# A change to a kernel

A Trainium2 kernel in raw Bass. Each change is traced through the code before it is run; then its result is given, and at the end why.

## The inputs

The reference program's inputs, by name, type and shape:

~~~text
x: float32 [64, 64, 512]
itok_B_0_6: int32 [64]
itok_B_1_198: int32 [64]
cond_1: float32 [64, 1]
itok_B_0_7: int32 [64]
L0_cond_W: float32 [512, 512]
L0_cond_A: float32 [8, 16, 512]
L0_cond_Bm: float32 [8, 512, 16]
L0_cond_scalings: float32 [8]
L1_cond_weights: float32 [200, 64, 64]
L2_cond_Wq: float32 [512, 512]
L2_cond_Wk: float32 [512, 512]
L2_cond_Wv: float32 [512, 512]
L2_cond_Wo: float32 [512, 512]
L3_cond_weights: float32 [8, 64, 64]
~~~

## The kernel

This version passes the check below.

~~~python
import math
from contextlib import ExitStack
import concourse.bass as bass
from concourse import mybir
F32 = mybir.dt.float32
F32R = mybir.dt.float32r
I32 = mybir.dt.int32
ALU = mybir.AluOpType
ACT = mybir.ActivationFunctionType
AX = mybir.AxisListType
P = 128
SEQS, S, D = 64, 64, 512
NC = D // P
TILES = 2
PT = TILES * P
PAIRS = SEQS * S // PT
PSEQ = PT // S
SEQT = P // S
HEADS, HD = 16, 32
HP = HEADS // 2
ADAPTERS, RANK = 8, 16
MASKED = -1.0e30
BETA_MAX = 4.0
BANK = 512
NW = 5
W0, WQ, WK, WV, WO = range(NW)
LOADED = (W0, WK, WQ, WV, WO)
STAGES = 3
def cond_resid_kernel(nc, x, idx0, idx1, cond, idx3, W, A, Bm, scal, w1, Wq, Wk, Wv, Wo, w3, out):
    weights = {W0: W, WQ: Wq, WK: Wk, WV: Wv, WO: Wo}
    x_v = x.rearrange("(i t b) s d -> i (b s) t d", t=TILES, b=SEQT)
    out_v = out.rearrange("(i t b) s d -> i (b s) t d", t=TILES, b=SEQT)
    b_parts = nc.dram_tensor("b_parts", [2, ADAPTERS * RANK, D], F32, kind="Internal").ap()
    with ExitStack() as ctx:
        def sb(name, shape, dt=F32):
            return ctx.enter_context(nc.sbuf_tensor(name, shape, dt))
        def sem(name):
            return ctx.enter_context(nc.semaphore(name))
        ctx.enter_context(nc.allow_non_contiguous_dma(reason="a few small tables are loaded once"))
        ident = sb("ident", [P, P])
        mask = sb("mask", [P, S])
        block_mask = sb("block_mask", [P, P])
        idx0_row = sb("idx0_row", [1, SEQS], I32)
        idx0_all = sb("idx0_all", [P, SEQS], I32)
        idx0_f = sb("idx0_f", [P, SEQS])
        scal_all = sb("scal_all", [P, ADAPTERS])
        scal_of = sb("scal_of", [P, ADAPTERS, SEQS])
        scal_sum = sb("scal_sum", [P, SEQS])
        own_rows = sb("own_rows", [PSEQ * RANK, PSEQ])
        scal_rows = sb("scal_rows", [PSEQ * RANK, PAIRS, PSEQ])
        idx1_row = sb("idx1_row", [1, SEQS], I32)
        idx3_row = sb("idx3_row", [1, SEQS], I32)
        cond_all = sb("cond_all", [P, SEQS])
        beta = sb("beta", [P, PAIRS * TILES])
        w_hi = sb("w_hi", [P, NW, NC, D], F32R)
        w_lo = sb("w_lo", [P, NW, NC, D], F32R)
        a_all = sb("a_all", [P, NC, 2, P], F32R)
        b_hi = sb("b_hi", [P, D], F32R)
        b_lo = sb("b_lo", [P, D], F32R)
        x_in = sb("x_in", [P, TILES, D])
        xT_hi = sb("xT_hi", [P, NC, PT], F32R)
        xT_lo = sb("xT_lo", [P, NC, PT], F32R)
        a_sel = sb("a_sel", [P, NC, 2, PSEQ * RANK], F32R)
        b_sel = sb("b_sel", [3 * SEQT * RANK, TILES, D], F32R)
        xa_low = sb("xa_low", [PSEQ * RANK, PT])
        xa_sum = sb("xa_sum", [PSEQ * RANK, PT])
        xa = sb("xa", [PSEQ * RANK, PT])
        xa_hi = sb("xa_hi", [PSEQ * RANK, PT], F32R)
        xa_parts = sb("xa_parts", [3 * SEQT * RANK, TILES, P], F32R)
        x0 = sb("x0", [P, TILES, D])
        x1T = sb("x1T", [P, NC, PT])
        x1T_hi = sb("x1T_hi", [P, NC, PT], F32R)
        x1T_lo = sb("x1T_lo", [P, NC, PT], F32R)
        q_bd = sb("q_bd", [P, TILES, HP, P])
        k_bd = sb("k_bd", [P, TILES, HP, P])
        v_bd = sb("v_bd", [P, TILES, SEQT, HP, 2 * HD])
        probs = sb("probs", [P, TILES, HEADS * S])
        row_max = sb("row_max", [P, TILES, HEADS])
        row_sum = sb("row_sum", [P, TILES, HEADS])
        row_inv = sb("row_inv", [P, TILES, HEADS])
        probsT = sb("probsT", [P, TILES, HP * P])
        attnT_hi = sb("attnT_hi", [P, NC, PT], F32R)
        attnT_lo = sb("attnT_lo", [P, NC, PT], F32R)
        x2_hi = sb("x2_hi", [P, TILES, D], F32R)
        x2_lo = sb("x2_lo", [P, TILES, D], F32R)
        y = sb("y", [P, TILES, D])
        w1_in = sb("w1_in", [P, TILES, P])
        w3_in = sb("w3_in", [P, TILES, P])
        w1_bd = sb("w1_bd", [P, TILES, P])
        w3_bd = sb("w3_bd", [P, TILES, P])
        w3_hi = sb("w3_hi", [P, TILES, P], F32R)
        w3_lo = sb("w3_lo", [P, TILES, P], F32R)
        a_nat = y[:, 0, :]
        b_nat = y[:, 1, :].rearrange("p (c n) -> p c n", c=NC)
        stage = [probsT[:].rearrange("p t (c d) -> p (t c) d", d=D),
                 probs[:].rearrange("p t (c d) -> p (t c) d", d=D),
                 sb("stage2", [P, NC, D])[:]]
        banks = ctx.enter_context(nc.psum_tensor("banks", [P, 8 * BANK], F32))
        bank = [banks[:, b * BANK:(b + 1) * BANK] for b in range(8)]
        banks_23 = banks[:, 2 * BANK:4 * BANK]
        banks_56 = banks[:, 5 * BANK:7 * BANK]
        small_loaded = sem("small_loaded")
        ab_loaded = sem("ab_loaded")
        w_loaded = [sem(f"w_loaded{k}") for k in range(NW)]
        x_loaded = sem("x_loaded")
        b_parts_stored = sem("b_parts_stored")
        b_loaded = sem("b_loaded")
        w1_loaded = sem("w1_loaded")
        w3_loaded = sem("w3_loaded")
        y_stored = sem("y_stored")
        consts_step = sem("consts_step")
        w_in_zeroed = sem("w_in_zeroed")
        zeroed = sem("zeroed")
        turned = sem("turned")
        turned_hi = sem("turned_hi")
        turned_lo = sem("turned_lo")
        tables_step = sem("tables_step")
        tables_done = sem("tables_done")
        xT_mm = sem("xT_mm")
        xa_mm = sem("xa_mm")
        x0_mm = sem("x0_mm")
        x1_mm = sem("x1_mm")
        k_mm = sem("k_mm")
        q_mm = sem("q_mm")
        v_mm = sem("v_mm")
        s_mm = sem("s_mm")
        pT_mm = sem("pT_mm")
        av_mm = sem("av_mm")
        x2_mm = sem("x2_mm")
        y_mm = sem("y_mm")
        xT_hi_done = sem("xT_hi_done")
        xT_split = sem("xT_split")
        a_ready = sem("a_ready")
        xa_low_done = sem("xa_low_done")
        xa_summed = sem("xa_summed")
        xa_scaled = sem("xa_scaled")
        xa_hi_done = sem("xa_hi_done")
        xa_hi_placed = sem("xa_hi_placed")
        xa_lo_placed = sem("xa_lo_placed")
        x0_done = sem("x0_done")
        x1T_done = sem("x1T_done")
        x1_hi_done = sem("x1_hi_done")
        x1_split = sem("x1_split")
        k_placed_act = sem("k_placed_act")
        k_placed_dve = sem("k_placed_dve")
        q_placed_act = sem("q_placed_act")
        q_placed_dve = sem("q_placed_dve")
        v_placed_act = sem("v_placed_act")
        v_placed_dve = sem("v_placed_dve")
        s_masked = sem("s_masked")
        s_max = sem("s_max")
        s_less_max = sem("s_less_max")
        exp_done = sem("exp_done")
        sum_done = sem("sum_done")
        inv_done = sem("inv_done")
        probs_done = sem("probs_done")
        pT_copied_act = sem("pT_copied_act")
        pT_copied_dve = sem("pT_copied_dve")
        attn_hi_done = sem("attn_hi_done")
        attn_split = sem("attn_split")
        x2_hi_done = sem("x2_hi_done")
        x2_split = sem("x2_split")
        y_copied = sem("y_copied")
        w1_ready = sem("w1_ready")
        w3_added = sem("w3_added")
        w3_hi_done = sem("w3_hi_done")
        w3_ready = sem("w3_ready")
        SMALL_DMAS = 4
        AB_DMAS = 1 + NC
        GROUPS_BEFORE_PAIR0 = NC + 2
        GROUPS = NW * NC + 2
        def bank_of_group(g):
            return bank[3 + g % 4]
        def heads(ap):
            return ap.rearrange("p (h k) -> p h k", k=S)
        def tok(t):
            return slice(t * P, (t + 1) * P)
        def half(b):
            return slice(b * 64, (b + 1) * 64)
        def place_k(copy, r, h, b):
            row = r * 64 + h * HD
            src = banks_56[row:row + HD, :].rearrange("p (m t b s) -> p b t m s", m=NC, t=TILES, b=SEQT)[:, b]
            return copy(k_bd[b * 64 + h * HD:b * 64 + (h + 1) * HD, :, r::2, h * S:(h + 1) * S], src)
        def place_q(copy, r, b):
            src = banks_23[half(r), :].rearrange("p (m t b s) -> p b t m s", m=NC, t=TILES, b=SEQT)[:, b]
            return copy(q_bd[half(b), :, r::2, b * S:(b + 1) * S], src)
        def place_v(copy, t, b, h):
            src = bank[4 if t == 0 else 1][half(b), :].rearrange("p (m h e) -> p h m e", h=2, e=HD)[:, h]
            return copy(v_bd[half(h), t, b, :, h * HD:(h + 1) * HD], src)
        block = ctx.enter_context(nc.Block())
        @block.sync
        def _(sp):
            for counted_from_one in (y_copied, y_stored, w3_added, y_mm):
                sp.sem_inc(counted_from_one, 1)
            sp.dma_start(idx1_row[:], idx1.rearrange("(a n) -> a n", a=1)).then_inc(w1_loaded, 16)
            sp.dma_start(idx3_row[:], idx3.rearrange("(a n) -> a n", a=1)).then_inc(w3_loaded, 16)
            sp.dma_start(stage[0], W.rearrange("(c p) d -> p c d", p=P)).then_inc(w_loaded[0], 16)
            sp.dma_start(x_in[:], x_v[0]).then_inc(x_loaded, 16)
            sp.dma_start(a_nat, A.rearrange("n r d -> (n r) d")).then_inc(ab_loaded, 16)
            for c in range(NC):
                sp.dma_start(b_nat[:, c, :].rearrange("p (n r) -> p n r", r=RANK),
                             Bm[:, c * P:(c + 1) * P, :].rearrange("n p r -> p n r")).then_inc(ab_loaded, 16)
            sp.dma_start(idx0_row[:], idx0.rearrange("(a n) -> a n", a=1)).then_inc(small_loaded, 16)
            sp.dma_start(idx0_all[:], idx0.partition_broadcast(P)).then_inc(small_loaded, 16)
            sp.dma_start(cond_all[:], cond.rearrange("n a -> (n a)").partition_broadcast(P)).then_inc(small_loaded, 16)
            sp.dma_start(scal_all[:], scal.partition_broadcast(P)).then_inc(small_loaded, 16)
            for k in (1, 2):
                sp.dma_start(stage[k], weights[LOADED[k]].rearrange("(c p) d -> p c d", p=P))\
                    .then_inc(w_loaded[k], 16)
            def gather(dst, table, row, rows, arrived, i):
                for t in range(TILES):
                    for b in range(SEQT):
                        at = sp.value_load(row[0:1, bass.ds(i * PSEQ + t * SEQT + b, 1)], min_val=0, max_val=rows - 1)
                        sp.dma_start(dst[half(b), t, half(b)], table[bass.ds(at, 1), :, :].rearrange("a c e -> (a c) e"))\
                            .then_inc(arrived, 16)
            def gather_b(i):
                for t in range(TILES):
                    for b in range(SEQT):
                        at = sp.value_load(idx0_row[0:1, bass.ds(i * PSEQ + t * SEQT + b, 1)],
                                           min_val=0, max_val=ADAPTERS - 1)
                        for k, part in enumerate((0, 0, 1)):
                            row = (k * SEQT + b) * RANK
                            sp.dma_start(b_sel[row:row + RANK, t, :].bitcast(F32), b_parts[part, bass.ds(at * RANK, RANK), :])\
                                .then_inc(b_loaded, 16)
            sp.wait_ge(w_in_zeroed, 2)
            sp.wait_ge(w1_loaded, 16)
            sp.wait_ge(w3_loaded, 16)
            gather(w1_in, w1, idx1_row, w1.shape[0], w1_loaded, 0)
            sp.wait_ge(turned_lo, GROUPS_BEFORE_PAIR0)
            for part, b_part in enumerate((b_hi, b_lo)):
                sp.dma_start(b_parts[part], b_part[:].bitcast(F32)).then_inc(b_parts_stored, 16)
            sp.wait_ge(b_parts_stored, 16 * 2)
            gather_b(0)
            for k in (3, 4):
                sp.wait_ge(turned, GROUPS_BEFORE_PAIR0 + (k - 3) * NC)
                sp.dma_start(stage[k % STAGES], weights[LOADED[k]].rearrange("(c p) d -> p c d", p=P))\
                    .then_inc(w_loaded[k], 16)
            sp.wait_ge(x0_done, TILES)
            sp.dma_start(x_in[:], x_v[1]).then_inc(x_loaded, 16)
            def step(i, next_gather=True, next_x=True):
                if next_gather:
                    sp.wait_ge(w1_ready, i + 1)
                    gather(w1_in, w1, idx1_row, w1.shape[0], w1_loaded, i + 1)
                    gather_b(i + 1)
                sp.wait_ge(w3_added, 1 + i)
                gather(w3_in, w3, idx3_row, w3.shape[0], w3_loaded, i)
                if next_x:
                    sp.wait_ge(x0_done, TILES * (i + 2))
                    sp.dma_start(x_in[:], x_v[i + 2] if isinstance(i, int)
                                 else x_v[bass.ds(i + 2, 1)].rearrange("a p t d -> (a p) t d")).then_inc(x_loaded, 16)
                sp.wait_ge(y_copied, 1 + TILES * (i + 1))
                sp.dma_start(out_v[i] if isinstance(i, int)
                             else out_v[bass.ds(i, 1)].rearrange("a p t d -> (a p) t d"), y[:]).then_inc(y_stored, 16)
            with sp.Fori(0, PAIRS - 2) as i:
                step(i)
            step(PAIRS - 2, next_x=False)
            step(PAIRS - 1, next_gather=False, next_x=False)
            sp.wait_ge(y_stored, 1 + 16 * PAIRS)
        @block.tensor
        def _(pe):
            def turn(g, pieces):
                if g >= 4:
                    pe.wait_ge(turned_lo, g - 3)
                for c, piece in enumerate(pieces):
                    last = nc.tensor.transpose(bank_of_group(g)[:, c * P:(c + 1) * P], piece, ident[:])
                last.then_inc(turned, 1)
            def turn_matrix(k, g):
                pe.wait_ge(w_loaded[k], 16)
                for dc in range(NC):
                    turn(g + dc, [stage[k % STAGES][:, oc, dc * P:(dc + 1) * P] for oc in range(NC)])
            def split_products(out_ap, pairs):
                n = len(pairs)
                for k, (s_hi, s_lo, m_hi, m_lo) in enumerate(pairs):
                    nc.tensor.matmul(out_ap, s_hi, m_hi, start=(k == 0), stop=False)
                    nc.tensor.matmul(out_ap, s_hi, m_lo, start=False, stop=False)
                    last = nc.tensor.matmul(out_ap, s_lo, m_hi, start=False, stop=(k == n - 1))
                return last
            def turn_x(i):
                pe.wait_ge(x_loaded, 16 * (i + 1))
                if not (isinstance(i, int) and i == 0):
                    pe.wait_ge(y_copied, 1 + TILES * (i - 1))
                for t in range(TILES):
                    for c in range(NC):
                        last = nc.tensor.transpose(bank[t][:, c * P:(c + 1) * P],
                                                   x_in[:, t, c * P:(c + 1) * P], ident[:])
                    last.then_inc(xT_mm, 1)
            def adapters_down(i):
                pe.wait_ge(a_ready, i + 1)
                pe.wait_ge(xT_split, TILES * (i + 1))
                for c in range(NC):
                    for part in (xT_hi, xT_lo):
                        last = nc.tensor.matmul(bank[2][:, 0:PT], a_sel[:, c, :, :].rearrange("p a n -> p (a n)"),
                                                part[:, c, :], start=(c == 0 and part is xT_hi),
                                                stop=(c == NC - 1 and part is xT_lo))
                last.then_inc(xa_mm, 1)
            def layer0_dense(i):
                for t in range(TILES):
                    for c in range(NC):
                        nc.tensor.matmul(bank[3 + t][:], xT_hi[:, c, tok(t)], w_hi[:, W0, c, :],
                                         start=(c == 0), stop=False)
                        nc.tensor.matmul(bank[3 + t][:], xT_hi[:, c, tok(t)], w_lo[:, W0, c, :],
                                         start=False, stop=False)
                        nc.tensor.matmul(bank[3 + t][:], xT_lo[:, c, tok(t)], w_hi[:, W0, c, :],
                                         start=False, stop=False)
            def adapters_up(i):
                pe.wait_ge(b_loaded, 16 * 3 * PSEQ * (i + 1))
                pe.wait_ge(xa_hi_placed, i + 1)
                pe.wait_ge(xa_lo_placed, i + 1)
                for t in range(TILES):
                    nc.tensor.matmul(bank[3 + t][:], xa_parts[:, t, :], b_sel[:, t, :],
                                     start=False, stop=True).then_inc(x0_mm, 1)
            def layer1(i):
                pe.wait_ge(w1_ready, i + 1)
                for t in range(TILES):
                    pe.wait_ge(x0_done, TILES * i + t + 1)
                    for c in range(NC):
                        last = nc.tensor.matmul(bank[(7 + t) % 8][:, c * P:(c + 1) * P],
                                                x0[:, t, c * P:(c + 1) * P], w1_bd[:, t, :],
                                                start=True, stop=True)
                    last.then_inc(x1_mm, 1)
            def project_T(w, first_bank, m):
                return split_products(
                    bank[first_bank + m // 2][:, (m % 2) * PT:(m % 2 + 1) * PT],
                    [(w_hi[:, w, c, m * P:(m + 1) * P], w_lo[:, w, c, m * P:(m + 1) * P],
                      x1T_hi[:, c, :], x1T_lo[:, c, :]) for c in range(NC)])
            def keys(i, chunks):
                if chunks[0] == 0:
                    pe.wait_ge(x1_split, TILES * (i + 1))
                for m in chunks:
                    last = project_T(WK, 5, m)
                if chunks[-1] == NC - 1:
                    last.then_inc(k_mm, 1)
            def queries(i):
                pe.wait_ge(y_copied, 1 + TILES * i)
                for m in range(NC):
                    last = project_T(WQ, 2, m)
                last.then_inc(q_mm, 1)
            def values(t):
                split_products(bank[4 if t == 0 else 1][:],
                               [(x1T_hi[:, c, tok(t)], x1T_lo[:, c, tok(t)], w_hi[:, WV, c, :], w_lo[:, WV, c, :])
                                for c in range(NC)]).then_inc(v_mm, 1)
            def scores(i, t):
                if t == 0:
                    for placed in (k_placed_act, k_placed_dve, q_placed_act, q_placed_dve):
                        pe.wait_ge(placed, i + 1)
                for hp in range(HP):
                    b = (5 + 2 * t + hp // 4) % 8
                    last = nc.tensor.matmul(bank[b][:, hp % 4 * P:(hp % 4 + 1) * P], q_bd[:, t, hp, :],
                                            k_bd[:, t, hp, :], start=True, stop=True)
                last.then_inc(s_mm, 1)
            def turn_probs(i, t):
                pe.wait_ge(probs_done, TILES * i + t + 1)
                for hp in range(HP):
                    b = (5 + 2 * t + hp // 4) % 8
                    last = nc.tensor.transpose(bank[b][:, hp % 4 * P:(hp % 4 + 1) * P],
                                               probs[:, t, hp * P:(hp + 1) * P], ident[:])
                last.then_inc(pT_mm, 1)
            def attend(i, t):
                pe.wait_ge(pT_copied_act, TILES * i + t + 1)
                pe.wait_ge(pT_copied_dve, TILES * i + t + 1)
                if t == 0:
                    pe.wait_ge(v_placed_act, TILES * (i + 1))
                    pe.wait_ge(v_placed_dve, TILES * (i + 1))
                for hp in range(HP):
                    for b in range(SEQT):
                        at = hp * P + b * S
                        last = nc.tensor.matmul(
                            bank[1 + t][half(hp % 2), hp // 2 * P + b * S:hp // 2 * P + (b + 1) * S],
                            v_bd[:, t, b, hp, :], probsT[:, t, at:at + S], start=True, stop=True)
                last.then_inc(av_mm, 1)
            def turn_x1(i):
                for t in range(TILES):
                    for c in range(NC):
                        nc.tensor.matmul(bank[5 + t][:, c * P:(c + 1) * P], x1T[:, c, tok(t)], ident[:],
                                         is_transpose=True, start=(c == 0), stop=False, skip_group_check=True)
            def layer2_out(i, t):
                pe.wait_ge(attn_split, TILES * i + t + 1)
                for c in range(NC):
                    for s, m in ((attnT_hi, w_hi), (attnT_hi, w_lo), (attnT_lo, w_hi)):
                        last = nc.tensor.matmul(bank[5 + t][:], s[:, c, tok(t)], m[:, WO, c, :], start=False,
                                                stop=(c == NC - 1 and s is attnT_lo), skip_group_check=True)
                last.then_inc(x2_mm, 1)
            def layer3(i, t):
                if t == 0:
                    pe.wait_ge(w3_ready, i + 1)
                pe.wait_ge(x2_split, TILES * i + t + 1)
                split_products(bank[1 + t][:],
                               [(w3_hi[:, t, :], w3_lo[:, t, :], x2_hi[:, t, :], x2_lo[:, t, :])]).then_inc(y_mm, 1)
            def step(i, more=True):
                if more:
                    turn_x(i + 1)
                queries(i)
                values(0)
                scores(i, 0)
                if more:
                    pe.wait_ge(xT_split, TILES * (i + 2))
                scores(i, 1)
                values(1)
                if more:
                    adapters_down(i + 1)
                    pe.wait_ge(v_placed_act, TILES * i + 1)
                    pe.wait_ge(v_placed_dve, TILES * i + 1)
                    layer0_dense(i + 1)
                turn_probs(i, 0)
                turn_probs(i, 1)
                attend(i, 0)
                if more:
                    pe.wait_ge(xa_summed, i + 2)
                attend(i, 1)
                if more:
                    adapters_up(i + 1)
                turn_x1(i)
                layer2_out(i, 0)
                if more:
                    layer1(i + 1)
                layer2_out(i, 1)
                layer3(i, 0)
                if more:
                    keys(i + 1, [0, 1])
                layer3(i, 1)
                if more:
                    keys(i + 1, [2, 3])
            pe.wait_ge(consts_step, 9)
            turn_matrix(0, 0)
            pe.wait_ge(ab_loaded, 16 * AB_DMAS)
            turn(NC, [a_nat[:, c * P:(c + 1) * P] for c in range(NC)])
            turn(NC + 1, [b_nat[:, c, :] for c in range(NC)])
            turn_x(0)
            pe.wait_ge(turned_lo, GROUPS_BEFORE_PAIR0)
            adapters_down(0)
            layer0_dense(0)
            adapters_up(0)
            layer1(0)
            for k in range(1, NW):
                turn_matrix(k, GROUPS_BEFORE_PAIR0 + (k - 1) * NC)
            pe.wait_ge(turned_lo, GROUPS)
            keys(0, range(NC))
            with pe.Fori(0, PAIRS - 1) as i:
                step(i)
            step(PAIRS - 1, more=False)
        @block.scalar
        def _(act):
            def copy(dst, src):
                return nc.scalar.activation(dst, src, ACT.Copy)
            def take_hi(g, dst, view="p n -> p n"):
                act.wait_ge(turned, g + 1)
                sizes = {"c": NC} if "(" in view else {}
                copy(dst, bank_of_group(g)[:].rearrange(view, **sizes)).then_inc(turned_hi, 1)
            def x_hi(i):
                for t in range(TILES):
                    act.wait_ge(xT_mm, TILES * i + t + 1)
                    copy(xT_hi[:, :, tok(t)], bank[t][:].rearrange("p (c n) -> p c n", n=P)).then_inc(xT_hi_done, 1)
            def select_a(i):
                for n in range(PSEQ):
                    at = act.value_load(idx0_row[0:1, bass.ds(i * PSEQ + n, 1)], min_val=0, max_val=ADAPTERS - 1)
                    last = copy(a_sel[:, :, :, n * RANK:(n + 1) * RANK], a_all[:, :, :, bass.ds(at * RANK, RANK)])
                last.then_inc(a_ready, 1)
            def xa_low_part(i):
                act.wait_ge(xa_mm, i + 1)
                copy(xa_low[:], bank[2][half(1), 0:PT]).then_inc(xa_low_done, 1)
            def xa_hi_part(i):
                act.wait_ge(xa_scaled, i + 1)
                copy(xa_hi[:], xa[:]).then_inc(xa_hi_done, 1)
                act.wait_ge(xa_hi_done, i + 1)
                n = SEQT * RANK
                for t in range(TILES):
                    for part in (0, 2):
                        last = copy(xa_parts[part * n:(part + 1) * n, t, :], xa_hi[t * n:(t + 1) * n, tok(t)])
                last.then_inc(xa_hi_placed, 1)
            def x1_copy(i):
                for t in range(TILES):
                    act.wait_ge(x1_mm, TILES * i + t + 1)
                    copy(x1T[:, :, tok(t)], bank[(7 + t) % 8][:].rearrange("p (c n) -> p c n", n=P))\
                        .then_inc(x1T_done, 1)
            def place_heads(i):
                act.wait_ge(k_mm, i + 1)
                for h in range(2):
                    for b in range(SEQT):
                        last = place_k(copy, 0, h, b)
                last.then_inc(k_placed_act, 1)
            def place_queries(i):
                act.wait_ge(q_mm, i + 1)
                for b in range(SEQT):
                    last = place_q(copy, 0, b)
                last.then_inc(q_placed_act, 1)
            def place_values(i, t):
                act.wait_ge(v_mm, TILES * i + t + 1)
                for h in range(2):
                    last = place_v(copy, t, 0, h)
                last.then_inc(v_placed_act, 1)
            def exp(i, t):
                act.wait_ge(s_less_max, TILES * i + t + 1)
                nc.scalar.activation(probs[:, t, :], probs[:, t, :], ACT.Exp).then_inc(exp_done, 1)
            def x2_hi_part(i, t):
                act.wait_ge(x2_mm, TILES * i + t + 1)
                copy(x2_hi[:, t, :], bank[5 + t][:]).then_inc(x2_hi_done, 1)
            def step(i, more=True):
                place_heads(i)
                if more:
                    x_hi(i + 1)
                    select_a(i + 1)
                place_queries(i)
                place_values(i, 0)
                act.wait_ge(w3_added, 1 + i + 1)
                copy(w3_hi[:], w3_bd[:]).then_inc(w3_hi_done, 1)
                exp(i, 0)
                if more:
                    xa_low_part(i + 1)
                place_values(i, 1)
                exp(i, 1)
                if more:
                    xa_hi_part(i + 1)
                for t in range(TILES):
                    act.wait_ge(pT_mm, TILES * i + t + 1)
                    copy(probsT[:, t, 0:BANK], bank[(5 + 2 * t) % 8][:]).then_inc(pT_copied_act, 1)
                for t in range(TILES):
                    act.wait_ge(av_mm, TILES * i + t + 1)
                    copy(attnT_hi[:, :, tok(t)], bank[1 + t][:].rearrange("p (c n) -> p c n", n=P))\
                        .then_inc(attn_hi_done, 1)
                x2_hi_part(i, 0)
                if more:
                    x1_copy(i + 1)
                x2_hi_part(i, 1)
                act.wait_ge(y_stored, 1 + 16 * i)
                for t in range(TILES):
                    act.wait_ge(y_mm, 1 + TILES * i + t + 1)
                    copy(y[:, t, :], bank[1 + t][:]).then_inc(y_copied, 1)
            for c in range(NC):
                take_hi(c, w_hi[:, W0, c, :])
            take_hi(NC, a_all[:, :, 0, :], "p (c n) -> p c n")
            take_hi(NC + 1, b_hi[:])
            x_hi(0)
            act.wait_ge(turned_lo, NC + 1)
            act.wait_ge(small_loaded, 16 * SMALL_DMAS)
            select_a(0)
            xa_low_part(0)
            xa_hi_part(0)
            x1_copy(0)
            for k in range(1, NW):
                for c in range(NC):
                    take_hi(GROUPS_BEFORE_PAIR0 + (k - 1) * NC + c, w_hi[:, LOADED[k], c, :])
            act.wait_ge(zeroed, 3)
            with act.Fori(0, PAIRS - 1) as i:
                step(i)
            step(PAIRS - 1, more=False)
        @block.vector
        def _(dve):
            def copy(dst, src):
                return nc.vector.tensor_copy(dst, src)
            def rest(dst, whole, hi):
                return nc.vector.tensor_tensor(dst, whole, hi.bitcast(F32), ALU.subtract)
            def take_lo(g, dst, hi, view="p n -> p n"):
                dve.wait_ge(turned_hi, g + 1)
                sizes = {"c": NC} if "(" in view else {}
                rest(dst, bank_of_group(g)[:].rearrange(view, **sizes), hi).then_inc(turned_lo, 1)
            def x_lo(i):
                for t in range(TILES):
                    dve.wait_ge(xT_hi_done, TILES * i + t + 1)
                    rest(xT_lo[:, :, tok(t)], bank[t][:].rearrange("p (c n) -> p c n", n=P),
                         xT_hi[:, :, tok(t)]).then_inc(xT_split, 1)
            def sum_xa(i):
                dve.wait_ge(xa_low_done, i + 1)
                nc.vector.tensor_tensor(xa_sum[:], bank[2][half(0), 0:PT], xa_low[:], ALU.add).then_inc(xa_summed, 1)
            def scale_xa(i):
                dve.wait_ge(xa_summed, i + 1)
                nc.vector.tensor_tensor(
                    xa[:].rearrange("p (b s) -> p b s", s=S), xa_sum[:].rearrange("p (b s) -> p b s", s=S),
                    scal_rows[:, bass.ds(i, 1), :].rearrange("p a b -> p (a b)").unsqueeze(2)
                    .to_broadcast([PSEQ * RANK, PSEQ, S]), ALU.mult).then_inc(xa_scaled, 1)
            def xa_lo_part(i):
                dve.wait_ge(xa_hi_done, i + 1)
                n = SEQT * RANK
                for t in range(TILES):
                    rows = slice(t * n, (t + 1) * n)
                    last = rest(xa_parts[n:2 * n, t, :], xa[rows, tok(t)], xa_hi[rows, tok(t)])
                last.then_inc(xa_lo_placed, 1)
            def add_x(i):
                for t in range(TILES):
                    dve.wait_ge(x0_mm, TILES * i + t + 1)
                    nc.vector.tensor_tensor(x0[:, t, :], bank[3 + t][:], x_in[:, t, :], ALU.add)\
                        .then_inc(x0_done, 1)
            def x1_parts(i):
                for t in range(TILES):
                    dve.wait_ge(x1T_done, TILES * i + t + 1)
                    copy(x1T_hi[:, :, tok(t)], x1T[:, :, tok(t)]).then_inc(x1_hi_done, 1)
                    dve.wait_ge(x1_hi_done, TILES * i + t + 1)
                    rest(x1T_lo[:, :, tok(t)], x1T[:, :, tok(t)], x1T_hi[:, :, tok(t)]).then_inc(x1_split, 1)
            def x2_lo_part(i, t):
                dve.wait_ge(x2_hi_done, TILES * i + t + 1)
                rest(x2_lo[:, t, :], bank[5 + t][:], x2_hi[:, t, :]).then_inc(x2_split, 1)
            def place_values(i, t):
                dve.wait_ge(v_mm, TILES * i + t + 1)
                for h in range(2):
                    last = place_v(copy, t, 1, h)
                last.then_inc(v_placed_dve, 1)
            def less_max(i, t):
                dve.wait_ge(s_max, TILES * i + t + 1)
                dve.wait_ge(s_less_max, TILES * i + t)
                nc.vector.tensor_tensor(heads(probs[:, t, :]), heads(probs[:, t, :]),
                                        row_max[:, t, :].unsqueeze(2).to_broadcast([P, HEADS, S]),
                                        ALU.subtract).then_inc(s_less_max, 1)
            def mask_and_max(i, t):
                dve.wait_ge(s_mm, TILES * i + t + 1)
                for n in range(2):
                    last = nc.vector.scalar_tensor_tensor(
                        out=heads(probs[:, t, n * BANK:(n + 1) * BANK]), in0=heads(bank[(5 + 2 * t + n) % 8][:]),
                        scalar=beta[:, bass.ds(i * TILES + t, 1)],
                        in1=mask[:].unsqueeze(1).to_broadcast([P, HEADS // 2, S]), op0=ALU.mult, op1=ALU.add)
                last.then_inc(s_masked, 1)
                dve.wait_ge(s_masked, TILES * i + t + 1)
                nc.vector.tensor_reduce(row_max[:, t, :], heads(probs[:, t, :]), AX.X, ALU.max).then_inc(s_max, 1)
            def sums(i, t):
                dve.wait_ge(exp_done, TILES * i + t + 1)
                nc.vector.tensor_reduce(row_sum[:, t, :], heads(probs[:, t, :]), AX.X, ALU.add).then_inc(sum_done, 1)
                dve.wait_ge(sum_done, TILES * i + t + 1)
                nc.vector.reciprocal(row_inv[:, t, :], row_sum[:, t, :]).then_inc(inv_done, 1)
                if t == 1:
                    dve.wait_ge(inv_done, TILES * i + t + 1)
                    dve.wait_ge(probs_done, TILES * i + t)
                    nc.vector.tensor_tensor(heads(probs[:, t, :]), heads(probs[:, t, :]),
                                            row_inv[:, t, :].unsqueeze(2).to_broadcast([P, HEADS, S]),
                                            ALU.mult).then_inc(probs_done, 1)
            def step(i, more=True):
                dve.wait_ge(k_mm, i + 1)
                for h in range(2):
                    for b in range(SEQT):
                        last = place_k(copy, 1, h, b)
                last.then_inc(k_placed_dve, 1)
                if more:
                    x_lo(i + 1)
                dve.wait_ge(q_mm, i + 1)
                for b in range(SEQT):
                    last = place_q(copy, 1, b)
                last.then_inc(q_placed_dve, 1)
                place_values(i, 0)
                mask_and_max(i, 0)
                mask_and_max(i, 1)
                less_max(i, 1)
                sums(i, 0)
                place_values(i, 1)
                sums(i, 1)
                if more:
                    sum_xa(i + 1)
                    scale_xa(i + 1)
                for t in range(TILES):
                    dve.wait_ge(pT_mm, TILES * i + t + 1)
                    copy(probsT[:, t, BANK:2 * BANK], bank[(6 + 2 * t) % 8][:]).then_inc(pT_copied_dve, 1)
                if more:
                    xa_lo_part(i + 1)
                for t in range(TILES):
                    dve.wait_ge(attn_hi_done, TILES * i + t + 1)
                    rest(attnT_lo[:, :, tok(t)], bank[1 + t][:].rearrange("p (c n) -> p c n", n=P),
                         attnT_hi[:, :, tok(t)]).then_inc(attn_split, 1)
                if more:
                    add_x(i + 1)
                x2_lo_part(i, 0)
                if more:
                    x1_parts(i + 1)
                x2_lo_part(i, 1)
            dve.wait_ge(small_loaded, 16 * SMALL_DMAS)
            dve.wait_ge(consts_step, 9)
            nc.vector.tensor_copy(idx0_f[:], idx0_all[:]).then_inc(tables_step, 1)
            for b in range(SEQT):
                nc.vector.tensor_scalar(beta[half(b), :], cond_all[half(b), b::SEQT], BETA_MAX,
                                        1.0 / math.sqrt(HD), ALU.min, ALU.mult).then_inc(tables_step, 1)
            dve.wait_ge(tables_step, 1 + SEQT)
            for n in range(ADAPTERS):
                nc.vector.tensor_scalar(scal_of[:, n, :], idx0_f[:], float(n), scal_all[:, n:n + 1],
                                        ALU.is_equal, ALU.mult).then_inc(tables_step, 1)
            dve.wait_ge(tables_step, 1 + SEQT + ADAPTERS)
            nc.vector.tensor_reduce(scal_sum[:], scal_of[:].rearrange("p n q -> p q n"), AX.X, ALU.add)\
                .then_inc(tables_step, 1)
            dve.wait_ge(tables_step, 2 + SEQT + ADAPTERS)
            rows = PSEQ * RANK
            nc.vector.tensor_tensor(scal_rows[:], scal_sum[0:rows, :].rearrange("p (i b) -> p i b", b=PSEQ),
                                    own_rows[:].unsqueeze(1).to_broadcast([rows, PAIRS, PSEQ]), ALU.mult)\
                .then_inc(tables_done, 1)
            dve.wait_ge(tables_done, 1)
            for c in range(NC):
                take_lo(c, w_lo[:, W0, c, :], w_hi[:, W0, c, :])
            take_lo(NC, a_all[:, :, 1, :], a_all[:, :, 0, :], "p (c n) -> p c n")
            take_lo(NC + 1, b_lo[:], b_hi[:])
            x_lo(0)
            sum_xa(0)
            scale_xa(0)
            xa_lo_part(0)
            add_x(0)
            x1_parts(0)
            for k in range(1, NW):
                for c in range(NC):
                    w = LOADED[k]
                    take_lo(GROUPS_BEFORE_PAIR0 + (k - 1) * NC + c, w_lo[:, w, c, :], w_hi[:, w, c, :])
            dve.wait_ge(zeroed, 3)
            with dve.Fori(0, PAIRS - 1) as i:
                step(i)
            step(PAIRS - 1, more=False)
        @block.gpsimd
        def _(pool):
            def add_identity(dst, src):
                return nc.gpsimd.tensor_tensor(dst[:], src[:], ident[:].unsqueeze(1).to_broadcast([P, TILES, P]),
                                               ALU.add)
            def build_w1(i):
                if not (isinstance(i, int) and i == 0):
                    pool.wait_ge(x1_mm, TILES * i)
                pool.wait_ge(w1_loaded, 16 * (1 + PSEQ) + 16 * PSEQ * i)
                add_identity(w1_bd, w1_in).then_inc(w1_ready, 1)
            def build_w3(i):
                pool.wait_ge(y_mm, 1 + TILES * i)
                pool.wait_ge(w3_loaded, 16 * (1 + PSEQ) + 16 * PSEQ * i)
                add_identity(w3_bd, w3_in).then_inc(w3_added, 1)
            def w3_lo_part(i):
                pool.wait_ge(w3_hi_done, i + 1)
                nc.gpsimd.tensor_tensor(w3_lo[:], w3_bd[:], w3_hi[:].bitcast(F32), ALU.subtract).then_inc(w3_ready, 1)
            def with_rows(op, t, rows, done):
                nc.gpsimd.tensor_tensor(heads(probs[:, t, :]), heads(probs[:, t, :]),
                                        rows[:, t, :].unsqueeze(2).to_broadcast([P, HEADS, S]), op).then_inc(done, 1)
            def step(i, more=True):
                build_w3(i)
                if more:
                    build_w1(i + 1)
                pool.wait_ge(s_max, TILES * i + 1)
                with_rows(ALU.subtract, 0, row_max, s_less_max)
                pool.wait_ge(inv_done, TILES * i + 1)
                with_rows(ALU.mult, 0, row_inv, probs_done)
                w3_lo_part(i)
            nc.gpsimd.memset(ident[:], 0.0).then_inc(consts_step, 1)
            nc.gpsimd.memset(block_mask[:], 0.0).then_inc(consts_step, 1)
            nc.gpsimd.memset(own_rows[:], 1.0).then_inc(consts_step, 1)
            pool.wait_ge(consts_step, 3)
            nc.gpsimd.affine_select(out=ident[:], in_=ident[:], compare_op=ALU.not_equal, fill=1.0, base=0,
                                    pattern=[[-1, P]], channel_multiplier=1).then_inc(consts_step, 1)
            nc.gpsimd.affine_select(out=block_mask[:], in_=block_mask[:], compare_op=ALU.is_ge, fill=MASKED, base=0,
                                    pattern=[[-1, P]], channel_multiplier=1).then_inc(consts_step, 1)
            nc.gpsimd.affine_select(out=own_rows[:], in_=own_rows[:], compare_op=ALU.is_ge, fill=0.0, base=0,
                                    pattern=[[-RANK, PSEQ]], channel_multiplier=1).then_inc(consts_step, 1)
            pool.wait_ge(consts_step, 6)
            nc.gpsimd.affine_select(out=own_rows[:], in_=own_rows[:], compare_op=ALU.is_ge, fill=0.0, base=RANK - 1,
                                    pattern=[[RANK, PSEQ]], channel_multiplier=-1).then_inc(consts_step, 1)
            pool.wait_ge(consts_step, 7)
            for b in range(SEQT):
                nc.gpsimd.tensor_copy(mask[half(b), :], block_mask[half(b), half(b)]).then_inc(consts_step, 1)
                pool.wait_ge(consts_step, 8 + b)
            nc.gpsimd.memset(w1_in[:], 0.0).then_inc(w_in_zeroed, 1)
            nc.gpsimd.memset(w3_in[:], 0.0).then_inc(w_in_zeroed, 1)
            for blocks in (k_bd, q_bd, v_bd):
                nc.gpsimd.memset(blocks[:], 0.0).then_inc(zeroed, 1)
            build_w1(0)
            with pool.Fori(0, PAIRS - 1) as i:
                step(i)
            step(PAIRS - 1, more=False)
_INS = ['x', 'itok_B_0_6', 'itok_B_1_198', 'cond_1', 'itok_B_0_7', 'L0_cond_W', 'L0_cond_A', 'L0_cond_Bm',
        'L0_cond_scalings', 'L1_cond_weights', 'L2_cond_Wq', 'L2_cond_Wk', 'L2_cond_Wv', 'L2_cond_Wo',
        'L3_cond_weights']
_OUTS = [((64, 64, 512), 'float32')]
def kernel(**inputs):
    import numpy as _np
    import concourse.bacc as _bacc
    from concourse import mybir as _mybir
    from concourse.bass_utils import run_bass_kernel_spmd as _run
    nc = _bacc.Bacc("TRN2", target_bir_lowering=False, num_devices=1)
    arrays, args = {}, []
    for name in _INS:
        a = _np.ascontiguousarray(inputs[name])
        arrays[f"in_{name}_dram"] = a
        args.append(nc.dram_tensor(f"in_{name}_dram", a.shape, _mybir.dt.from_np(a.dtype), kind="ExternalInput").ap())
    for i, (shape, dtype) in enumerate(_OUTS):
        dt = _mybir.dt.from_np(_np.dtype(dtype))
        args.append(nc.dram_tensor(f"out_{i}_dram", shape, dt, kind="ExternalOutput").ap())
    cond_resid_kernel(nc, *args)
    r = _run(nc, [arrays], core_ids=[0])
    got = tuple(r.results[0][f"out_{i}_dram"] for i in range(len(_OUTS)))
    return got[0]
~~~

## The check

Each version is built for the chip and then run in the instruction-level simulator with its race detector on. The run must end, and the outputs must be finite and agree with the reference within bounds. A version can fail by a data race, a semaphore race, a deadlock, NaN or inf, wrong values, a read of memory that it has not written, or a refusal by the build. The simulator fills memory that was never written with NaN and refuses most reads of bytes that still belong to an earlier tile.

## Change 1, to the kernel above

~~~diff
--- before.py
+++ after.py
@@ -207,54 +207,60 @@
             for k in (1, 2):
                 sp.dma_start(stage[k], weights[LOADED[k]].rearrange("(c p) d -> p c d", p=P))\
                     .then_inc(w_loaded[k], 16)
-            def gather(dst, table, row, rows, arrived, i):
-                for t in range(TILES):
-                    for b in range(SEQT):
-                        at = sp.value_load(row[0:1, bass.ds(i * PSEQ + t * SEQT + b, 1)], min_val=0, max_val=rows - 1)
-                        sp.dma_start(dst[half(b), t, half(b)], table[bass.ds(at, 1), :, :].rearrange("a c e -> (a c) e"))\
-                            .then_inc(arrived, 16)
-            def gather_b(i):
-                for t in range(TILES):
-                    for b in range(SEQT):
-                        at = sp.value_load(idx0_row[0:1, bass.ds(i * PSEQ + t * SEQT + b, 1)],
-                                           min_val=0, max_val=ADAPTERS - 1)
-                        for k, part in enumerate((0, 0, 1)):
-                            row = (k * SEQT + b) * RANK
-                            sp.dma_start(b_sel[row:row + RANK, t, :].bitcast(F32), b_parts[part, bass.ds(at * RANK, RANK), :])\
-                                .then_inc(b_loaded, 16)
+            def pair_indices(row, rows, i):
+                return [sp.value_load(row[0:1, bass.ds(i * PSEQ + n, 1)], min_val=0, max_val=rows - 1)
+                        for n in range(PSEQ)]
+            def gather(dst, table, at, arrived):
+                for n in range(PSEQ):
+                    t, b = divmod(n, SEQT)
+                    sp.dma_start(dst[half(b), t, half(b)], table[bass.ds(at[n], 1), :, :].rearrange("a c e -> (a c) e"))\
+                        .then_inc(arrived, 16)
+            def gather_b(at):
+                for n in range(PSEQ):
+                    t, b = divmod(n, SEQT)
+                    for k, part in enumerate((0, 0, 1)):
+                        row = (k * SEQT + b) * RANK
+                        sp.dma_start(b_sel[row:row + RANK, t, :].bitcast(F32),
+                                     b_parts[part, bass.ds(at[n] * RANK, RANK), :]).then_inc(b_loaded, 16)
             sp.wait_ge(w_in_zeroed, 2)
             sp.wait_ge(w1_loaded, 16)
             sp.wait_ge(w3_loaded, 16)
-            gather(w1_in, w1, idx1_row, w1.shape[0], w1_loaded, 0)
+            gather(w1_in, w1, pair_indices(idx1_row, w1.shape[0], 0), w1_loaded)
+            gather(w3_in, w3, pair_indices(idx3_row, w3.shape[0], 0), w3_loaded)
             sp.wait_ge(turned_lo, GROUPS_BEFORE_PAIR0)
             for part, b_part in enumerate((b_hi, b_lo)):
                 sp.dma_start(b_parts[part], b_part[:].bitcast(F32)).then_inc(b_parts_stored, 16)
+            sp.wait_ge(small_loaded, 16 * SMALL_DMAS)
             sp.wait_ge(b_parts_stored, 16 * 2)
-            gather_b(0)
+            gather_b(pair_indices(idx0_row, ADAPTERS, 0))
             for k in (3, 4):
                 sp.wait_ge(turned, GROUPS_BEFORE_PAIR0 + (k - 3) * NC)
                 sp.dma_start(stage[k % STAGES], weights[LOADED[k]].rearrange("(c p) d -> p c d", p=P))\
                     .then_inc(w_loaded[k], 16)
             sp.wait_ge(x0_done, TILES)
             sp.dma_start(x_in[:], x_v[1]).then_inc(x_loaded, 16)
-            def step(i, next_gather=True, next_x=True):
-                if next_gather:
+            gather_b(pair_indices(idx0_row, ADAPTERS, 1))
+            def step(i, left):
+                if left >= 1:
+                    at1 = pair_indices(idx1_row, w1.shape[0], i + 1)
+                    at3 = pair_indices(idx3_row, w3.shape[0], i + 1)
                     sp.wait_ge(w1_ready, i + 1)
-                    gather(w1_in, w1, idx1_row, w1.shape[0], w1_loaded, i + 1)
-                    gather_b(i + 1)
-                sp.wait_ge(w3_added, 1 + i)
-                gather(w3_in, w3, idx3_row, w3.shape[0], w3_loaded, i)
-                if next_x:
+                    gather(w1_in, w1, at1, w1_loaded)
+                    sp.wait_ge(w3_added, 1 + (i + 1))
+                    gather(w3_in, w3, at3, w3_loaded)
+                if left >= 2:
+                    at0 = pair_indices(idx0_row, ADAPTERS, i + 2)
                     sp.wait_ge(x0_done, TILES * (i + 2))
                     sp.dma_start(x_in[:], x_v[i + 2] if isinstance(i, int)
                                  else x_v[bass.ds(i + 2, 1)].rearrange("a p t d -> (a p) t d")).then_inc(x_loaded, 16)
+                    gather_b(at0)
                 sp.wait_ge(y_copied, 1 + TILES * (i + 1))
                 sp.dma_start(out_v[i] if isinstance(i, int)
                              else out_v[bass.ds(i, 1)].rearrange("a p t d -> (a p) t d"), y[:]).then_inc(y_stored, 16)
             with sp.Fori(0, PAIRS - 2) as i:
-                step(i)
-            step(PAIRS - 2, next_x=False)
-            step(PAIRS - 1, next_gather=False, next_x=False)
+                step(i, 2)
+            step(PAIRS - 2, 1)
+            step(PAIRS - 1, 0)
             sp.wait_ge(y_stored, 1 + 16 * PAIRS)
         @block.tensor
         def _(pe):
~~~

### Trace

1. The diff in order, all on the SP queue.
 - `gather` and `gather_b` are split: `pair_indices` loads PSEQ = 4 registers from `idx1_row`, `idx3_row` or `idx0_row`, and the DMA loops use `at[n]` with `t, b = divmod(n, SEQT)`.
 - The prologue adds the gather of pair 0 into `w3_in` (`w3_loaded`).
 - The prologue adds `sp.wait_ge(small_loaded, 16 * SMALL_DMAS)`.
 - The prologue adds a gather of pair 1 into `b_sel` (`b_loaded`) after the wait on `x0_done`.
 - In `step`, the w3 gather is for pair i+1 behind `w3_added >= 1 + (i + 1)`, and the b gather is for pair i+2 behind `x0_done`.
 - The flags become `left` = 2, 1 or 0.

2. Constants: PT = 256, PAIRS = 64*64/256 = 16, PSEQ = 4, SEQT = 2. One w gather adds 4*16 = 64. One b gather adds 12*16 = 192. For n = 0..3, `divmod(n, 2)` gives (0,0), (0,1), (1,0), (1,1), which is the old nested order, and the old index t*2+b equals n. Destinations `dst[half(b), t, half(b)]` and `b_sel[row:row + RANK, t, :]` keep their shapes; rows run to (2*2+1)*16+16 = 96, the height of `b_sel`.

3. Do the loop bounds cover each pair once and stay inside the tables? `Fori(0, 14)` runs i = 0..13 with left = 2, then 14 with 1, then 15 with 0. The w1 gather is pair 0, then i+1 = 1..15. The w3 gather is the same. The b gather is 0, 1, then i+2 = 2..15. The largest index is 15*4+3 = 63, the last of SEQS = 64. x loads are 0, 1, 2..15 as before. Every pair comes once.

4. Are the index rows present before `value_load`? `idx1_row` and `idx3_row` are covered by `w1_loaded >= 16` and `w3_loaded >= 16`; at those waits no gather has been issued, so 16 can only mean the index DMA. The Trainium skill's DMA page says that the full 16 means all data has landed. `idx0_row` is one of four DMAs counted in `small_loaded`, and the new wait for 64 requires all four. Later steps load from rows that are never rewritten.

5. `w3_in`, pair 0. The gather stands after `sp.wait_ge(w_in_zeroed, 2)`, the Pool memsets' counts for both inputs, so the zeroing is finished. Pool's `build_w3(0)` waits `w3_loaded` >= 80, that is the index row plus four gathers, and reads only after that.

6. Does the w3 gather of pair i+1 overwrite data still being read? The reader is `add_identity(w3_bd, w3_in).then_inc(w3_added, 1)`. SP's initial `sem_inc` makes the count 1; `build_w3(i)` takes it to i+2. The SP wait is `1 + (i + 1)` = i+2. At i = 0 this is 2, after `build_w3(0)`; at i = 7 it is 9; at i = 14 it is 16, and the gather brings pair 15. Pool's next wait is 80+64(i+1), which needs exactly this gather. No overlap, and no mixed count: gather i+1 cannot start until gather i's total was consumed.

7. Could that earlier wait hang SP? At step 0 it needs `build_w3(0)`: `y_mm` >= 1, given by SP's own increment, and the prologue gather. Pool reaches it after `build_w1(0)`, whose gather is issued earlier. At step i the need is `build_w3(i)`: `y_mm` >= 1+2i and gather i. SP's step i-1 ended on `y_copied` >= 1+2i, which needs both layer3 results of pair i-1, and gather i was issued in step i-1. Pool must finish step i-1, which waits on `s_max`, `inv_done` and `w3_hi_done` of that pair, all upstream of its layer3. In the same SP step, the w1 gather precedes the w3 wait, so `build_w1(i + 1)` after `build_w3(i)` is not starved. The chain moves forward.

8. `b_sel` is the moved write of most concern: gather_b(1) now comes in the prologue, and gather_b(i+2) runs nearly a step ahead. The reader is `adapters_up`, which waits 192(i+1) on `b_loaded`. In the prologue, `sp.wait_ge(x0_done, TILES)` = 2 needs `add_x(0)`, each tile of which waits on `x0_mm`, attached to the matmul that reads `b_sel[:, t, :]`. The matmul has completed, so both halves are free. In step i, `x0_done` >= 2(i+2) means add_x(i+1): 4 at i = 0, gather 2 follows; 18 at i = 7, gather 9; 30 at i = 13, gather 15. In each case the previous user is finished.

9. Can increments of two b gathers satisfy one wait? PE's wait for pair 1 is 384. gather_b(2) is issued only after x0 of pair 1, hence after PE passed 384. All 24 DMAs of gathers 0 and 1 must be complete for that value. This avoids the shared-semaphore fault that the Trainium skill's DMA page warns of, where a later DMA's increments fill an earlier count. Pair 9 needs 1920 and gather 9 ends exactly there.

10. Progress through `x0_done`. Step 0's wait for 4 needs adapters_up(1), whose b data was issued in the prologue, and turn_x(1), whose x was issued just before. It does not need anything SP issues later in that step; layer1(1) does need w1 of pair 1, issued earlier in it. At i = 14 the block is skipped: b and x of pair 15 left in step 13, w1 and w3 of pair 15 leave in step 14. Step 15 only stores y. No missing supply.

11. `x_in` for pair i+2 keeps its old guard, and add_x(i+1) also follows the PE turns of that `x_in`. `b_parts` is read only after its two stores, `b_parts_stored` >= 32. `y` stores and `y_stored` are unchanged; the removed `w3_added >= 1 + i` wait guarded only the moved gather.

12. Are the new instructions legal? They are the same `value_load` and DMA forms on SP. What differs is liveness: `at1` and `at3` hold 8 registers across two waits, `at0` four more across `x0_done`; each list is used before the next trip reloads it. The Trainium skill does not state a register count per sequencer, so a build refusal cannot be shown; twelve values per trip, eight live at once, is modest.

13. Weighing: no fault follows from the lines. The riskiest access is the early `b_sel` gather, closed by `sp.wait_ge(x0_done, TILES * (i + 2))` and the prologue's wait for 2; next is the w3 gather, closed by `sp.wait_ge(w3_added, 1 + (i + 1))`. The forecast is a pass, with register pressure as the remaining doubt.

Verdict before the run: it passes the check (chance of passing: 88 in 100).

### Result

The version passed the check.

## Why change 1 passed

A near version deadlocked:

~~~text
DeadlockException: Deadlock detected!
simulate(): machine quiescent with 29 timeline(s) still parked — deadlock:
  core 0 I-1534: parked on SemWait { wait: SyncWait { sync_type: semaphore, id: 124, ant_name: Some("x1_mm"), wait_mode: sem_ge_imm, wait_value: Some(1), wait_reg: None }, receive_overhead_ns: 8 }
  core 0 I-1823: parked on SemWait { wait: SyncWait { sync_type: semaphore, id: 123, ant_name: Some("x0_mm"), wait_mode: sem_ge_imm, wait_value: Some(1), wait_reg: None }, receive_overhead_ns: 7 }
[cut]
~~~

From that version to this one (the hunks that bear on the fault; one other is left out):

~~~diff
--- before.py
+++ after.py
@@ -208,27 +208,30 @@
                 sp.dma_start(stage[k], weights[LOADED[k]].rearrange("(c p) d -> p c d", p=P))\
                     .then_inc(w_loaded[k], 16)
-            def gather(dst, table, row, rows, arrived, i):
-                for t in range(TILES):
-                    for b in range(SEQT):
-                        at = sp.value_load(row[0:1, bass.ds(i * PSEQ + t * SEQT + b, 1)], min_val=0, max_val=rows - 1)
-                        sp.dma_start(dst[half(b), t, half(b)], table[bass.ds(at, 1), :, :].rearrange("a c e -> (a c) e"))\
-                            .then_inc(arrived, 16)
-            def gather_b(i):
-                for t in range(TILES):
-                    for b in range(SEQT):
-                        at = sp.value_load(idx0_row[0:1, bass.ds(i * PSEQ + t * SEQT + b, 1)],
-                                           min_val=0, max_val=ADAPTERS - 1)
-                        for k, part in enumerate((0, 0, 1)):
-                            row = (k * SEQT + b) * RANK
-                            sp.dma_start(b_sel[row:row + RANK, t, :].bitcast(F32),
-                                         b_parts[part, bass.ds(at * RANK, RANK), :]).then_inc(b_loaded, 16)
+            def pair_indices(row, rows, i):
+                return [sp.value_load(row[0:1, bass.ds(i * PSEQ + n, 1)], min_val=0, max_val=rows - 1)
+                        for n in range(PSEQ)]
+            def gather(dst, table, at, arrived):
+                for n in range(PSEQ):
+                    t, b = divmod(n, SEQT)
+                    sp.dma_start(dst[half(b), t, half(b)], table[bass.ds(at[n], 1), :, :].rearrange("a c e -> (a c) e"))\
+                        .then_inc(arrived, 16)
+            def gather_b(at):
+                for n in range(PSEQ):
+                    t, b = divmod(n, SEQT)
+                    for k, part in enumerate((0, 0, 1)):
+                        row = (k * SEQT + b) * RANK
+                        sp.dma_start(b_sel[row:row + RANK, t, :].bitcast(F32),
+                                     b_parts[part, bass.ds(at[n] * RANK, RANK), :]).then_inc(b_loaded, 16)
             sp.wait_ge(w_in_zeroed, 2)
             sp.wait_ge(w1_loaded, 16)
             sp.wait_ge(w3_loaded, 16)
-            gather(w1_in, w1, idx1_row, w1.shape[0], w1_loaded, 0)
-            gather(w3_in, w3, idx3_row, w3.shape[0], w3_loaded, 0)
+            gather(w1_in, w1, pair_indices(idx1_row, w1.shape[0], 0), w1_loaded)
+            gather(w3_in, w3, pair_indices(idx3_row, w3.shape[0], 0), w3_loaded)
             sp.wait_ge(turned_lo, GROUPS_BEFORE_PAIR0)
             for part, b_part in enumerate((b_hi, b_lo)):
                 sp.dma_start(b_parts[part], b_part[:].bitcast(F32)).then_inc(b_parts_stored, 16)
+            sp.wait_ge(small_loaded, 16 * SMALL_DMAS)
+            sp.wait_ge(b_parts_stored, 16 * 2)
+            gather_b(pair_indices(idx0_row, ADAPTERS, 0))
             for k in (3, 4):
                 sp.wait_ge(turned, GROUPS_BEFORE_PAIR0 + (k - 3) * NC)
~~~

The rule comes from the code: a queue must not park on a count whose producers need a DMA that the same queue issues later. The place most easily broken is the first `b_sel` gather, held by `gather_b(pair_indices(idx0_row, ADAPTERS, 0))` before `for k in (3, 4)`.

The near version's printed lines omit that call and its `b_parts_stored` wait. PE then parks in `adapters_up(0)` on `b_loaded` >= 192. SP passes `turned` >= 6 and parks at `turned` >= 10, because PE's `turn_matrix(1, ...)` comes after `layer1(0)`. Any `b_sel` gather that the near version issues after the printed lines lies behind that wait, so it never runs.

The message fits: I-1823 on `x0_mm` >= 1 is the first wait of `add_x(0)`, and I-1534 on `x1_mm` >= 1 that of `x1_copy(0)`. The PE and SP parks follow from the printed code; the message's lines for them are cut. The rest of the printed hunk loads the indices earlier and adds a `small_loaded` wait. That wait is already implied, since DVE waits `small_loaded` before any `turned_lo` increment.

In the steady loop, `x0_done` >= 2(i+2) frees `b_sel` before gather i+2, and `w3_added` >= i+2 frees `w3_in`. The pass is a simulator result; a chip run was not run.

The trace in hindsight. The forecast was right. Steps 8 to 10 decided it: `b_sel` reuse, unmixed `b_loaded` counts (192, 384, 1920) and supply in the loop all recount correctly. Step 3 counted pair 0's gather, but no step tested its place ahead of the `turned` >= 10 wait, which is the point the near version breaks.

Step 12 is false in "hold 8 registers across two waits": eight values span `w1_ready`, but `at1` is consumed before `w3_added`, so only the four of `at3` span that wait. Its open doubt about a build refusal over registers is settled for the build by the pass.

To carry over. When gathers on an in-order queue are moved earlier for later trips, check that the first trip's gather is still issued before any wait on that queue whose producer needs its data.
